# A change to a kernel

A Trainium2 kernel in Tile for eight cores. Each change is traced through the code before it is run; then its result is given, and at the end why.

## The inputs

From the reference program:

~~~python
kernel_name = 'mk_adj_ffn_d1_adj_r2_3ab2ab'
~~~

The reference program's inputs, by name, type and shape, before any split over the cores:

~~~text
x: bfloat16 [1354, 256]
adj: bfloat16 [1354, 1354]
L0_gnn_weight: bfloat16 [256, 256]
L0_gnn_bias: bfloat16 [256]
L0_ffn_router_w: bfloat16 [256, 8]
L0_ffn_router_b: bfloat16 [8]
L0_ffn_w1: bfloat16 [8, 256, 512]
L0_ffn_b1: bfloat16 [8, 512]
L0_ffn_wg: bfloat16 [8, 512, 512]
L0_ffn_bg: bfloat16 [8, 512]
L0_ffn_wv: bfloat16 [8, 512, 512]
L0_ffn_bv: bfloat16 [8, 512]
L0_ffn_w2: bfloat16 [8, 512, 256]
L0_ffn_b2: bfloat16 [8, 256]
~~~

## The kernel

This version passes the check below.

~~~python
import numpy as np
import concourse.bass as bass
from concourse import mybir
from concourse.masks import make_identity
F32 = mybir.dt.float32
BF = mybir.dt.bfloat16
ALU = mybir.AluOpType
ACT = mybir.ActivationFunctionType
GROUPS = [list(range(8))]
NTOK = 1354
D = 256
H = 512
NB = 48
BASE = NTOK - 8 * NB
DUP = 8 * 128 - BASE
CORES = ("core_a", "core_b", "hbm")
def input_shard_spec():
    e3 = (CORES, None, None)
    e2 = (CORES, None)
    return {
        "L0_ffn_w1": e3,
        "L0_ffn_wg": e3,
        "L0_ffn_wv": e3,
        "L0_ffn_w2": e3,
        "L0_ffn_b1": e2,
        "L0_ffn_bg": e2,
        "L0_ffn_bv": e2,
    }
def kernel(tc, ins, outs):
    nc = tc.nc
    out = outs[0]
    x, adj = ins["x"], ins["adj"]
    W, gb = ins["L0_gnn_weight"], ins["L0_gnn_bias"]
    rw, rb = ins["L0_ffn_router_w"], ins["L0_ffn_router_b"]
    w1, wg, wv, w2 = (ins["L0_ffn_" + k] for k in ("w1", "wg", "wv", "w2"))
    b1, bg, bv, b2 = (ins["L0_ffn_" + k] for k in ("b1", "bg", "bv", "b2"))
    with (
        tc.sbuf_pool(name="sb", bufs=1) as sb,
        tc.tile_pool(name="work", bufs=2) as wk,
        tc.psum_pool(name="pmm", bufs=4) as pmm,
        tc.psum_pool(name="py", bufs=2) as py,
        tc.psum_pool(name="pm", bufs=2) as pm,
        tc.manual_schedule(
            engines={mybir.EngineType.PE, mybir.EngineType.Activation, mybir.EngineType.DVE, mybir.EngineType.Pool}
        ),
    ):
        def T(shape, dt, name):
            return sb.tile(shape, dt, name=name)
        V, A, G, PE = nc.vector, nc.scalar, nc.gpsimd, nc.tensor
        pid = nc.sync.partition_id()
        w1s = T([128, 2, H], BF, "w1s")
        A.dma_start(out=w1s[:], in_=w1[0].rearrange("(m p) c -> p m c", p=128))
        pida = nc.scalar.partition_id()
        PB = DUP // 3
        adjs = T([128, 11, 176], BF, "adjs")
        xk = T([128, 11, D], BF, "xk")
        xA = T([128, D], BF, "xA")
        xB = T([NB, D], BF, "xB")
        Wb = T([128, 2, D], BF, "Wb")
        G.dma_start(out=Wb[:], in_=W.rearrange("(m p) c -> p m c", p=128))
        ident = T([128, 128], BF, "ident")
        make_identity(nc, ident[:])
        gbr = T([1, D], BF, "gbr")
        G.dma_start(out=gbr[:], in_=gb[:].unsqueeze(0))
        rbr = T([1, 8], BF, "rbr")
        G.dma_start(out=rbr[:], in_=rb[:].unsqueeze(0))
        G.memset(xk[0:PB, 8:11, :], 0.0)
        rowsA = adj[0:1024, :].rearrange("(k p) c -> p k c", p=128)
        rowsB = adj[BASE:NTOK, :].rearrange("(p f) c -> p f c", f=3)
        nc.sync.dma_start(out=adjs[:, 0:8, 0:128], in_=rowsA[:, :, bass.ds(pid * 128, 128)])
        A.dma_start(out=xB[:], in_=x[bass.ds(pida * NB + BASE, NB), :])
        A.dma_start(out=adjs[:, 0:8, 128:176], in_=rowsA[:, :, bass.ds(pida * NB + BASE, NB)])
        nc.sync.dma_start(out=xA[:], in_=x[bass.ds(pid * 128, 128), :])
        nc.sync.dma_start(out=adjs[:, 8:11, 0:128], in_=rowsB[:, :, bass.ds(pid * 128, 128)])
        A.dma_start(out=adjs[:, 8:11, 128:176], in_=rowsB[:, :, bass.ds(pida * NB + BASE, NB)])
        rowsX = x[0:1024, :].rearrange("(k p) c -> p k c", p=128)
        nc.sync.dma_start(out=xk[:, 0:8, :], in_=rowsX)
        late = []
        late.append(nc.sync.dma_start(out=xk[PB:128, 8:11, :], in_=x[1024:NTOK, :].rearrange("(p f) c -> p f c", f=3)))
        wgs = T([128, 4, H], BF, "wgs")
        late.append(nc.sync.dma_start(out=wgs[:], in_=wg[0].rearrange("(m p) c -> p m c", p=128)))
        wvs = T([128, 4, H], BF, "wvs")
        late.append(nc.sync.dma_start(out=wvs[:], in_=wv[0].rearrange("(m p) c -> p m c", p=128)))
        w2s = T([128, 4, D], BF, "w2s")
        late.append(nc.sync.dma_start(out=w2s[:], in_=w2[0].rearrange("(m p) c -> p m c", p=128)))
        warm = T([128, 512], BF, "warm")
        V.memset(warm[:], 0.0)
        sq0 = T([128, 1], F32, "sq0")
        V.memset(sq0[:], 1.0)
        epsc = T([128, 1], F32, "epsc")
        V.memset(epsc[:], 1e-5)
        ones = T([1, 128], BF, "ones")
        V.memset(ones[:], 1.0)
        onec = T([128, 2], BF, "onec")
        V.memset(onec[:], 1.0)
        V.memset(onec[0:PB, 1:2], 0.0)
        mean_m = T([128, 128], BF, "mean_m")
        V.memset(mean_m[:], -1.0 / D)
        ebase = T([128, 8], F32, "ebase")
        V.memset(ebase[:], float(np.e))
        iota = T([128, 8], F32, "iota")
        for e in range(8):
            V.memset(iota[:, e : e + 1], float(e))
        s_own = T([128, 2], F32, "s_own")
        s_all = T([128, 11], F32, "s_all")
        tTa = [T([128, 2, 8, 64], BF, "tTa0"), T([128, 2, 8, 64], BF, "tTa1")]
        tTb = T([128, 2, 8, NB], BF, "tTb")
        yra = T([128, 8, D], BF, "yra")
        yrb = T([128, 3, D], BF, "yrb")
        outa = T([128, 8, D], BF, "outa")
        outb = T([NB, 8, D], BF, "outb")
        def dummy(n):
            for _ in range(n):
                wp = pmm.tile([128, 512], F32, name="wp", tag="mm")
                PE.matmul(wp[:], warm[:, 0:128], warm[:], start=True, stop=True)
        with tc.collective(
            replica_groups=GROUPS,
            shared_outs=[s_all[:], tTa[0][:], tTa[1][:], tTb[:], yra[:], yrb[:, 0:2], yrb[:, 2], outa[:], outb[0:32], outb[32:NB]],
            sems=10,
        ) as cc:
            S = cc.sems
            SP_ = ((0, 128), (1, NB))
            w1T = T([128, 4, D], BF, "w1T")
            dummy(5)
            tp = pmm.tile([128, 4, D], BF, name="tp", tag="mm")
            for h in range(4):
                for m in range(2):
                    PE.transpose(tp[:, h, m * 128 : m * 128 + 128], w1s[:, m, h * 128 : h * 128 + 128], ident[:])
            wm = py.tile([128, 2, D], F32, name="wm", tag="y")
            for m in range(2):
                PE.matmul(wm[:, m, :], ident[:], Wb[:, m, :], start=True, stop=False)
                PE.matmul(wm[:, m, :], mean_m[:], Wb[:, 0, :], start=False, stop=False)
                PE.matmul(wm[:, m, :], mean_m[:], Wb[:, 1, :], start=False, stop=True)
            Whi = T([128, 2, D], BF, "Whi")
            Wlo = T([128, 2, D], BF, "Wlo")
            A.copy(w1T[:, 0:2, :], tp[:, 0:2, :])
            A.copy(Whi[:], wm[:])
            A.sqrt(sq0[:], sq0[:])
            V.tensor_copy(w1T[:, 2:4, :], tp[:, 2:4, :])
            V.tensor_tensor(Wlo[:], wm[:], Whi[:], op=ALU.subtract)
            gbp = py.tile([128, 512], F32, name="gbp", tag="y")
            dummy(2)
            PE.matmul(gbp[:, 0:D], ones[:], gbr[:], start=True, stop=True)
            sel = T([NB, 3, 8, 16], BF, "sel")
            G.tensor_copy(sel[:], ident[0:NB, 0:NB].rearrange("t (p f) -> t f p", f=3).unsqueeze(2).to_broadcast([NB, 3, 8, 16]))
            mask_ps = pm.tile([128, 3, NB], BF, name="mask_ps", tag="m")
            for f in range(3):
                PE.transpose(mask_ps[:, f, :], sel[:, f].rearrange("t e p -> t (e p)"), ident[:NB, :NB])
            mask = T([128, 3, NB], BF, "mask")
            for f in range(3):
                V.tensor_copy(mask[:, f].rearrange("q (g p) -> q g p", p=16), mask_ps[:, f].rearrange("q (p g) -> q g p", g=3))
            emask = T([128, 8], F32, "emask")
            V.tensor_reduce(emask[:], ident[:].rearrange("q (e p) -> q e p", p=16), axis=mybir.AxisListType.X, op=ALU.add)
            ms = []
            for P, xt in ((NB, xB), (128, xA)):
                st = wk.tile([128, 6], F32, name="st")
                mv = wk.tile([128, 2], F32, name="mv")
                V.bn_stats(st[:P], xt[:])
                V.bn_aggr(mv[:P], st[:P])
                ms.insert(0, mv)
            deg = pm.tile([128, 512], F32, name="deg", tag="m")
            degb = pm.tile([128, 512], F32, name="degb", tag="m")
            for i, (dg, P, o, k0, k1) in enumerate(
                ((deg, 128, 0, 0, 8), (deg, 128, 0, 8, 11), (degb, NB, 128, 0, 8), (degb, NB, 128, 8, 11))
            ):
                for k in range(k0, k1):
                    oc = onec[:, 0:1] if k < 8 else onec[:, 1:2]
                    PE.matmul(dg[:P, 0:1], adjs[:, k, o : o + P], oc, start=(k == 0), stop=(k == 10))
                dummy((2, 1, 0, 5)[i])
            q = T([128, 8], F32, "q")
            dgs = (deg, degb)
            last = None
            for c, P in SP_:
                v = V.scalar_tensor_tensor(q[:P, c : c + 1], ms[c][:P, 1:2], 1e-5, dgs[c][:P, 0:1], op0=ALU.add, op1=ALU.mult)
                last = v
                A.sqrt(q[:P, 2 + c : 3 + c], q[:P, c : c + 1])
            for c, P in SP_:
                V.reciprocal(s_own[:P, c : c + 1], q[:P, 2 + c : 3 + c])
            n = cc.remote_dma_broadcast_einops(s_all[:, 0:8], s_own[:, 0:1], remote_sem=S[0], repeat="R p f -> S p (R f)")
            n += cc.remote_dma_broadcast_einops(
                s_all[:, 8:11], s_own[:NB, 1:2], remote_sem=S[0], repeat="R (p f) o -> S (R p) (f o)", sizes={"f": 3, "o": 1}
            )
            cc.wait_inc(S[0], n, acquire=[s_all[:]])
            for d in late:
                tc.add_manual_dep(
                    d.ins,
                    last.ins.name,
                    mybir.DependencyInfo(mybir.DependencyClass.Sync, mybir.DependencyReason.DATA),
                    reason="the exchange of s goes first on the DMA queues",
                )
            xb = [T([128, D], F32, "xbA"), T([NB, D], F32, "xbB")]
            V.tensor_tensor(xb[0][:], xA[:], gbp[:, 0:D], op=ALU.add)
            V.tensor_tensor(xb[1][:], xB[:], gbp[:NB, 0:D], op=ALU.add)
            dsc = T([128, 2], F32, "dsc")
            for c, P in SP_:
                A.sqrt(q[:P, 4 + c : 5 + c], dgs[c][:P, 0:1])
                V.reciprocal(dsc[:P, c : c + 1], q[:P, 4 + c : 5 + c])
            brow = T([12, 128], BF, "brow")
            G.dma_start(out=brow[0:4, :], in_=b1.rearrange("o (k p) -> (o k) p", p=128))
            G.dma_start(out=brow[4:8, :], in_=bg.rearrange("o (k p) -> (o k) p", p=128))
            G.dma_start(out=brow[8:12, :], in_=bv.rearrange("o (k p) -> (o k) p", p=128))
            rws = T([128, 2, 8], BF, "rws")
            G.dma_start(out=rws[:], in_=rw.rearrange("(m p) c -> p m c", p=128))
            b2s = T([8, D], BF, "b2s")
            G.dma_start(out=b2s[:], in_=b2[:, :])
            ahi = T([128, 11, 176], BF, "ahi")
            alo = T([128, 11, 176], BF, "alo")
            zps = [pmm.tile([128, 512], F32, name="zps%d" % m, tag="mm") for m in range(2)]
            order = list(range(11))
            for i, k in enumerate(order):
                A.activation(ahi[:, k, :], adjs[:, k, :], ACT.Copy, scale=s_all[:, k : k + 1])
                V.scalar_tensor_tensor(
                    alo[:, k, :], adjs[:, k, :], s_all[:, k : k + 1], ahi[:, k, :], op0=ALU.mult, op1=ALU.subtract
                )
                lw = [xk[:, k, m * 128 : m * 128 + 128] for m in range(2)]
                for m in range(2):
                    PE.matmul(zps[m][:, 0:176], lw[m], ahi[:, k, :], start=(i == 0), stop=False)
                    PE.matmul(zps[m][:, 0:176], lw[m], alo[:, k, :], start=False, stop=(i == 10))
            zhi = T([128, 2, 176], BF, "zhi")
            zlo = T([128, 2, 176], BF, "zlo")
            for m in range(2):
                A.copy(zhi[:, m, :], zps[m][:, 0:176])
                V.tensor_tensor(zlo[:, m, :], zps[m][:, 0:176], zhi[:, m, :], op=ALU.subtract)
            x1 = [T([128, D], F32, "x1A"), T([NB, D], F32, "x1B")]
            tT = [T([128, 2, 128], BF, "tT0"), T([128, 2, NB], BF, "tT1")]
            thi = [T([128, D], BF, "thiA"), T([NB, D], BF, "thiB")]
            mvs = []
            yps = []
            wc = [T([128, 2, H], BF, "wc0"), T([128, 2, H], BF, "wc1")]
            fps = {}
            def fold(i, m, hs, eng=None):
                ws = (wgs, wvs)[i]
                if hs[0] == 0:
                    fps[i, m] = pmm.tile([128, 512], F32, name="ps", tag="mm")
                ps = fps[i, m]
                for h in hs:
                    PE.matmul(ps[:], w1T[:, h, m * 128 : m * 128 + 128], ws[:, h, :], start=(h == 0), stop=(h == 3))
                if eng is A:
                    A.copy(wc[i][:, m, :], ps[:])
                elif eng is V:
                    V.tensor_copy(wc[i][:, m, :], ps[:])
            fold(0, 0, [0, 1])
            for c, P in SP_:
                o = 128 * c
                yp = pm.tile([128, 512], F32, name="yp", tag="m")
                combos = [(zhi, Whi, 0), (zhi, Wlo, 0), (zhi, Whi, 1), (zhi, Wlo, 1), (zlo, Whi, 0), (zlo, Whi, 1)]
                for i, (a, b, m) in enumerate(combos):
                    PE.matmul(yp[:P, 0:D], a[:, m, o : o + P], b[:, m, :], start=(i == 0), stop=(i == 5))
                yps.append(yp)
            q2 = T([128, 6], F32, "q2")
            def add_x(c, P):
                V.scalar_tensor_tensor(x1[c][:P], yps[c][:P, 0:D], dsc[:P, c : c + 1], xb[c][:P], op0=ALU.mult, op1=ALU.add)
            def bn(c, P):
                st = wk.tile([128, 6], F32, name="st2")
                V.bn_stats(st[:P], x1[c][:P])
                return st
            def aggr(c, P, st):
                mv = T([128, 2], F32, "mvs%d" % c)
                V.bn_aggr(mv[:P], st[:P])
                A.activation(q2[:P, 3 * c + 1 : 3 * c + 2], mv[:P, 1:2], ACT.Sqrt, bias=epsc[:P])
                mvs.append(mv)
            def norm(c, P):
                V.reciprocal(q2[:P, 3 * c + 2 : 3 * c + 3], q2[:P, 3 * c + 1 : 3 * c + 2])
                V.tensor_scalar(thi[c][:P], x1[c][:P], mvs[c][:P, 0:1], q2[:P, 3 * c + 2 : 3 * c + 3], op0=ALU.subtract, op1=ALU.mult)
            def move_cols(c, dst, src, copy):
                if c == 0:
                    copy(dst[:], src[:])
                else:
                    for m in range(2):
                        copy(dst[:, m, :NB].rearrange("q (p f) -> q f p", f=3), src[:, m, :NB].rearrange("q (f p) -> q f p", p=16))
            def tpose(c, P):
                tps = pm.tile([128, 2, 128], BF, name="tps", tag="m")
                for m in range(2):
                    PE.transpose(tps[:, m, :P], thi[c][:P, m * 128 : m * 128 + 128], ident[:P, :P])
                move_cols(c, tT[c], tps, V.tensor_copy)
            def tsend(dst, src, s):
                n = cc.remote_dma_broadcast_einops(dst[:], src, remote_sem=s, repeat="R p m t -> S p m R t")
                cc.wait_inc(s, n, acquire=[dst[:]])
            bps = py.tile([128, 8], F32, name="bps", tag="y")
            bias = T([128, 8], F32, "bias")
            def biases(i):
                ws = (wgs, wvs)[i]
                for ft in range(4):
                    j = 4 * i + ft
                    for h in range(4):
                        PE.matmul(bps[:, j : j + 1], ws[:, h, ft * 128 : ft * 128 + 128], bcol[:, h : h + 1], start=(h == 0), stop=(h == 3))
                V.tensor_tensor(bias[:, 4 * i : 4 * i + 4], bps[:, 4 * i : 4 * i + 4], bcol[:, 4 + 4 * i : 8 + 4 * i], op=ALU.add)
            bcol = T([128, 12], BF, "bcol")
            bc_ps = py.tile([128, 12], BF, name="bc_ps", tag="y")
            PE.transpose(bc_ps[:], brow[:], ident[:12, :12])
            add_x(0, 128)
            aggr(0, 128, bn(0, 128))
            A.copy(bcol[:], bc_ps[:])
            fold(0, 0, [2, 3], A)
            fold(0, 1, [0, 1, 2, 3])
            add_x(1, NB)
            norm(0, 128)
            stB = bn(1, NB)
            tpose(0, 128)
            tsend(tTa[0], tT[0][:, :, 0:64], S[1])
            tsend(tTa[1], tT[0][:, :, 64:128], S[2])
            aggr(1, NB, stB)
            biases(0)
            A.copy(wc[0][:, 1, :], fps[0, 1][:])
            fold(1, 0, [0, 1, 2, 3])
            norm(1, NB)
            tpose(1, NB)
            tsend(tTb, tT[1][:], S[3])
            V.tensor_copy(wc[1][:, 0, :], fps[1, 0][:])
            sl0 = T([128, 1], F32, "sl0")
            A.activation(sl0[:], q2[:, 1:2], ACT.Silu)
            fold(1, 1, [0, 1, 2, 3], V)
            gates = [T([128, 8], BF, "gA"), T([NB, 8], BF, "gB")]
            gT = [T([8, 128], BF, "gTA"), T([8, NB], BF, "gTB")]
            diagA = T([128, 8, 128], BF, "diagA")
            gmat = T([128, 3, NB], BF, "gmat")
            def router_pool_a(c, P):
                t32 = wk.tile([128, D], F32, name="t32")
                G.tensor_scalar(t32[:P], x1[c][:P], mvs[c][:P, 0:1], q2[:P, 3 * c + 2 : 3 * c + 3], op0=ALU.subtract, op1=ALU.mult)
                tlo = wk.tile([128, D], BF, name="tlo")
                G.tensor_tensor(tlo[:P], t32[:P], thi[c][:P], op=ALU.subtract)
                return tlo
            def router_tr(c, P, tlo):
                tps = pm.tile([128, 2, 128], BF, name="tpl", tag="m")
                for m in range(2):
                    PE.transpose(tps[:, m, :P], tlo[:P, m * 128 : m * 128 + 128], ident[:P, :P])
                tTlo = wk.tile([128, 2, 128], BF, name="tTlo")
                move_cols(c, tTlo, tps, A.copy)
                return tTlo
            def router_score(c, P, tTlo):
                sp = pm.tile([128, 512], F32, name="sp", tag="m")
                PE.matmul(sp[:P, 0:8], ones[:, :P], rbr[:], start=True, stop=False)
                for i, (a, m) in enumerate([(tT[c], 0), (tT[c], 1), (tTlo, 0), (tTlo, 1)]):
                    PE.matmul(sp[:P, 0:8], a[:, m, :P], rws[:, m, :], start=False, stop=(i == 3))
                sc = wk.tile([128, 8], F32, name="sc")
                V.tensor_copy(sc[:P], sp[:P, 0:8])
                mx = wk.tile([128, 8], F32, name="mx")
                V.max(mx[:P], sc[:P])
                ix = wk.tile([128, 8], mybir.dt.uint32, name="ix")
                V.max_index(ix[:P], mx[:P], sc[:P])
                ixf = wk.tile([128, 2], F32, name="ixf")
                G.tensor_copy(ixf[:P], ix[:P, 0:2])
                ex = wk.tile([128, 8], F32, name="ex")
                G.tensor_scalar(ex[:P], sc[:P], mx[:P, 0:1], None, op0=ALU.subtract)
                G.tensor_tensor(ex[:P], ebase[:P], ex[:P], op=ALU.pow)
                m1 = wk.tile([128, 8], F32, name="m1")
                m2 = wk.tile([128, 8], F32, name="m2")
                G.tensor_scalar(m1[:P], iota[:P], ixf[:P, 0:1], None, op0=ALU.is_equal)
                G.tensor_scalar(m2[:P], iota[:P], ixf[:P, 1:2], None, op0=ALU.is_equal)
                G.tensor_tensor(m1[:P], m1[:P], m2[:P], op=ALU.add)
                G.tensor_tensor(m1[:P], m1[:P], ex[:P], op=ALU.mult)
                return ex, m1
            def router_gate(c, P, ex, m1):
                sm = wk.tile([128, 2], F32, name="sm")
                V.tensor_reduce(sm[:P, 0:1], ex[:P], axis=mybir.AxisListType.X, op=ALU.add)
                V.reciprocal(sm[:P, 1:2], sm[:P, 0:1])
                V.tensor_scalar(gates[c][:P], m1[:P], sm[:P, 1:2], None, op0=ALU.mult)
                if c == 0:
                    G.tensor_tensor(
                        diagA[:],
                        ident[:].unsqueeze(1).to_broadcast([128, 8, 128]),
                        gates[0][:].unsqueeze(2).to_broadcast([128, 8, 128]),
                        op=ALU.mult,
                    )
            def router_gt(c, P):
                gp = pm.tile([8, 128], BF, name="gp", tag="m")
                PE.transpose(gp[:, :P], gates[c][:P], ident[:P, :P])
                if c == 0:
                    V.tensor_copy(gT[0][:], gp[:])
                else:
                    V.tensor_copy(gT[1][:].rearrange("e (f p) -> e f p", p=16), gp[:, :NB].rearrange("e (p f) -> e f p", f=3))
            def router_gmat():
                gq = pm.tile([128, 3, 8], F32, name="gq", tag="m")
                for f in range(3):
                    PE.matmul(gq[:, f, :], sel[:, f].rearrange("t e p -> t (e p)"), gates[1][:], start=True, stop=True)
                gm = T([128, 3, 8], F32, "gm")
                V.tensor_tensor(gm[:], gq[:], emask[:].unsqueeze(1).to_broadcast([128, 3, 8]), op=ALU.mult)
                gc = T([128, 3], F32, "gc")
                V.tensor_reduce(gc[:], gm[:], axis=mybir.AxisListType.X, op=ALU.add)
                G.tensor_tensor(gmat[:], mask[:], gc[:].unsqueeze(2).to_broadcast([128, 3, NB]), op=ALU.mult)
            tloA = router_pool_a(0, 128)
            tloB = router_pool_a(1, NB)
            ysa = [T([128, 4, D], BF, "ysa0"), T([128, 4, D], BF, "ysa1")]
            ysb = T([128, 3, D], BF, "ysb")
            def hid(gated, rhs, N, ft, mid=None):
                gps = pmm.tile([128, 512], F32, name="gps", tag="mm")
                vps = pmm.tile([128, 512], F32, name="vps", tag="mm")
                for ps, w in ((gps, wc[0]), (vps, wc[1])):
                    if mid and ps is vps:
                        mid()
                    for m in range(2):
                        PE.matmul(ps[:, 0:N], w[:, m, ft * 128 : ft * 128 + 128], rhs[:, m, :], start=(m == 0), stop=(m == 1))
                sg = wk.tile([128, 512], BF, name="sg")
                A.activation(sg[:, 0:N], gps[:, 0:N], ACT.Silu, bias=bias[:, ft : ft + 1])
                V.scalar_tensor_tensor(
                    gated[:, ft, :], vps[:, 0:N], bias[:, 4 + ft : 5 + ft], sg[:, 0:N], op0=ALU.add, op1=ALU.mult
                )
            def ymm(cols, dst, eng):
                yp = py.tile([128, D], F32, name="yps", tag="y")
                for ft in range(4):
                    PE.matmul(yp[:], cols(ft), w2s[:, ft, :], start=(ft == 0), stop=(ft == 3))
                (A.copy if eng is A else V.tensor_copy)(dst, yp[:])
            gt = [T([128, 4, 512], BF, "gt0"), T([128, 4, 512], BF, "gt1"), T([128, 4, 8 * NB], BF, "gt2")]
            rh = [t[:].rearrange("p m r t -> p m (r t)") for t in (tTa[0], tTa[1], tTb)]
            def ya(g, f, eng):
                ymm(lambda ft: gt[g][:, ft, f:512:4], ysa[g][:, f, :], eng)
            def yb(f, eng):
                ymm(lambda ft: gt[2][:, ft, f : 8 * NB : 3], ysb[:, f, :], eng)
            def a2a(dst, src, s):
                return cc.remote_dma_broadcast_einops(dst, src, remote_sem=s, rearrange="R (S p) f d -> S (p f) R d")
            resA = T([128, D], BF, "resA")
            resB = T([NB, D], BF, "resB")
            def finish(cp, c, lo, hi, res, dst, s):
                V.tensor_tensor(res[lo:hi], cp[lo:hi, 0:D], x1[c][lo:hi], op=ALU.add)
                n = cc.remote_dma_broadcast_einops(dst[lo:hi], res[lo:hi], remote_sem=s, repeat="R p d -> S p R d")
                cc.wait_inc(s, n, acquire=[dst[lo:hi]])
            def combine_a():
                cp = pm.tile([128, 512], F32, name="cp", tag="m")
                PE.matmul(cp[:, 0:D], gT[0][:], b2s[:], start=True, stop=False)
                for e in range(8):
                    PE.matmul(cp[:, 0:D], diagA[:, e, :], yra[:, e, :], start=False, stop=(e == 7))
                finish(cp, 0, 0, 128, resA, outa, S[7])
            hid(gt[0], rh[0], 512, 0, lambda: biases(1))
            hid(gt[0], rh[0], 512, 1)
            hid(gt[0], rh[0], 512, 2)
            tTloA = router_tr(0, 128, tloA)
            hid(gt[0], rh[0], 512, 3)
            ra = router_score(0, 128, tTloA)
            hid(gt[1], rh[1], 512, 0)
            tTloB = router_tr(1, NB, tloB)
            ya(0, 0, A)
            hid(gt[1], rh[1], 512, 1)
            rb_ = router_score(1, NB, tTloB)
            ya(0, 1, A)
            hid(gt[1], rh[1], 512, 2)
            ya(0, 2, A)
            ya(0, 3, V)
            n = a2a(yra[0:64], ysa[0][:], S[4])
            hid(gt[1], rh[1], 512, 3)
            router_gate(0, 128, *ra)
            hid(gt[2], rh[2], 8 * NB, 0)
            ya(1, 0, A)
            ya(1, 1, V)
            ya(1, 2, A)
            ya(1, 3, V)
            n += a2a(yra[64:128], ysa[1][:], S[4])
            cc.wait_inc(S[4], n, acquire=[yra[:]])
            router_gt(0, 128)
            hid(gt[2], rh[2], 8 * NB, 1)
            router_gate(1, NB, *rb_)
            hid(gt[2], rh[2], 8 * NB, 2)
            hid(gt[2], rh[2], 8 * NB, 3)
            router_gt(1, NB)
            combine_a()
            yb(0, A)
            router_gmat()
            yb(1, V)
            n = cc.remote_dma_broadcast_einops(yrb[:, 0:2], ysb[:, 0:2], remote_sem=S[5], rearrange="R (S p) f d -> S (R p) f d")
            cc.wait_inc(S[5], n, acquire=[yrb[:, 0:2]])
            yb(2, A)
            n = cc.remote_dma_broadcast_einops(yrb[:, 2], ysb[:, 2], remote_sem=S[6], rearrange="R (S p) d -> S (R p) d")
            cc.wait_inc(S[6], n, acquire=[yrb[:, 2]])
            cp0 = pm.tile([128, 512], F32, name="cp0", tag="m")
            cp1 = pm.tile([128, 512], F32, name="cp1", tag="m")
            PE.matmul(cp0[:32, 0:D], gT[1][:, 0:32], b2s[:], start=True, stop=False)
            PE.matmul(cp1[:NB, 0:D], gT[1][:], b2s[:], start=True, stop=False)
            dummy(2)
            for f in range(2):
                PE.matmul(cp0[:32, 0:D], gmat[:, f, 0:32], yrb[:, f, :], start=False, stop=(f == 1))
            PE.matmul(cp1[:NB, 0:D], gmat[:, 2, :], yrb[:, 2, :], start=False, stop=True)
            finish(cp0, 1, 0, 32, resB, outb, S[8])
            finish(cp1, 1, 32, NB, resB, outb, S[9])
        r0 = DUP // NB
        b0 = DUP % NB
        r1 = BASE + r0 * NB
        nc.sync.dma_start(out=out[0:1024, :].rearrange("(r p) d -> p r d", p=128), in_=outa[:])
        nc.sync.dma_start(
            out=out[r1 + NB : NTOK, :].rearrange("(r b) d -> b r d", b=NB)[0:32], in_=outb[0:32, r0 + 1 : 8, :]
        )
        nc.scalar.dma_start(out=out[1024 : r1 + 32, :], in_=outb[b0:32, r0, :])
        nc.scalar.dma_start(out=out[r1:NTOK, :].rearrange("(r b) d -> b r d", b=NB)[32:NB], in_=outb[32:NB, r0:8, :])
~~~

## The check

Each version is built for the chip and then run in the instruction-level simulator with its race detector on. The run must end, and the outputs must be finite and agree with the reference within bounds. A version can fail by a data race, a semaphore race, a deadlock, NaN or inf, wrong values, a read of memory that it has not written, or a refusal by the build. The simulator fills memory that was never written with NaN and refuses most reads of bytes that still belong to an earlier tile. Tile gives a tile its slot at its first write; tiles of one tag take their slots in the order in which the code first writes them, while other ready work may be reordered; a deadlock over slots is found when the kernel is built.

## Change 1, to the kernel above

~~~diff
--- before.py
+++ after.py
@@ -109,6 +109,9 @@
         yrb = T([128, 3, D], BF, "yrb")
         outa = T([128, 8, D], BF, "outa")
         outb = T([NB, 8, D], BF, "outb")
+        def behind(dma, first, why):
+            info = mybir.DependencyInfo(mybir.DependencyClass.Sync, mybir.DependencyReason.DATA)
+            tc.add_manual_dep(dma.ins, first.ins.name, info, reason=why)
         def dummy(n):
             for _ in range(n):
                 wp = pmm.tile([128, 512], F32, name="wp", tag="mm")
@@ -133,24 +136,15 @@
                 PE.matmul(wm[:, m, :], mean_m[:], Wb[:, 1, :], start=False, stop=True)
             Whi = T([128, 2, D], BF, "Whi")
             Wlo = T([128, 2, D], BF, "Wlo")
+            A.sqrt(sq0[:], sq0[:])
             A.copy(w1T[:, 0:2, :], tp[:, 0:2, :])
             A.copy(Whi[:], wm[:])
-            A.sqrt(sq0[:], sq0[:])
             V.tensor_copy(w1T[:, 2:4, :], tp[:, 2:4, :])
-            V.tensor_tensor(Wlo[:], wm[:], Whi[:], op=ALU.subtract)
             gbp = py.tile([128, 512], F32, name="gbp", tag="y")
             dummy(2)
             PE.matmul(gbp[:, 0:D], ones[:], gbr[:], start=True, stop=True)
             sel = T([NB, 3, 8, 16], BF, "sel")
             G.tensor_copy(sel[:], ident[0:NB, 0:NB].rearrange("t (p f) -> t f p", f=3).unsqueeze(2).to_broadcast([NB, 3, 8, 16]))
-            mask_ps = pm.tile([128, 3, NB], BF, name="mask_ps", tag="m")
-            for f in range(3):
-                PE.transpose(mask_ps[:, f, :], sel[:, f].rearrange("t e p -> t (e p)"), ident[:NB, :NB])
-            mask = T([128, 3, NB], BF, "mask")
-            for f in range(3):
-                V.tensor_copy(mask[:, f].rearrange("q (g p) -> q g p", p=16), mask_ps[:, f].rearrange("q (p g) -> q g p", g=3))
-            emask = T([128, 8], F32, "emask")
-            V.tensor_reduce(emask[:], ident[:].rearrange("q (e p) -> q e p", p=16), axis=mybir.AxisListType.X, op=ALU.add)
             ms = []
             for P, xt in ((NB, xB), (128, xA)):
                 st = wk.tile([128, 6], F32, name="st")
@@ -158,6 +152,7 @@
                 V.bn_stats(st[:P], xt[:])
                 V.bn_aggr(mv[:P], st[:P])
                 ms.insert(0, mv)
+            V.tensor_tensor(Wlo[:], wm[:], Whi[:], op=ALU.subtract)
             deg = pm.tile([128, 512], F32, name="deg", tag="m")
             degb = pm.tile([128, 512], F32, name="degb", tag="m")
             for i, (dg, P, o, k0, k1) in enumerate(
@@ -166,7 +161,7 @@
                 for k in range(k0, k1):
                     oc = onec[:, 0:1] if k < 8 else onec[:, 1:2]
                     PE.matmul(dg[:P, 0:1], adjs[:, k, o : o + P], oc, start=(k == 0), stop=(k == 10))
-                dummy((2, 1, 0, 5)[i])
+                dummy((2, 1, 0, 4)[i])
             q = T([128, 8], F32, "q")
             dgs = (deg, degb)
             last = None
@@ -182,12 +177,7 @@
             )
             cc.wait_inc(S[0], n, acquire=[s_all[:]])
             for d in late:
-                tc.add_manual_dep(
-                    d.ins,
-                    last.ins.name,
-                    mybir.DependencyInfo(mybir.DependencyClass.Sync, mybir.DependencyReason.DATA),
-                    reason="the exchange of s goes first on the DMA queues",
-                )
+                behind(d, last, "the exchange of s goes first on the DMA queues")
             xb = [T([128, D], F32, "xbA"), T([NB, D], F32, "xbB")]
             V.tensor_tensor(xb[0][:], xA[:], gbp[:, 0:D], op=ALU.add)
             V.tensor_tensor(xb[1][:], xB[:], gbp[:NB, 0:D], op=ALU.add)
@@ -203,6 +193,9 @@
             G.dma_start(out=rws[:], in_=rw.rearrange("(m p) c -> p m c", p=128))
             b2s = T([8, D], BF, "b2s")
             G.dma_start(out=b2s[:], in_=b2[:, :])
+            mask_ps = pm.tile([128, 3, NB], BF, name="mask_ps", tag="m")
+            for f in range(3):
+                PE.transpose(mask_ps[:, f, :], sel[:, f].rearrange("t e p -> t (e p)"), ident[:NB, :NB])
             ahi = T([128, 11, 176], BF, "ahi")
             alo = T([128, 11, 176], BF, "alo")
             zps = [pmm.tile([128, 512], F32, name="zps%d" % m, tag="mm") for m in range(2)]
@@ -218,6 +211,11 @@
                     PE.matmul(zps[m][:, 0:176], lw[m], alo[:, k, :], start=False, stop=(i == 10))
             zhi = T([128, 2, 176], BF, "zhi")
             zlo = T([128, 2, 176], BF, "zlo")
+            mask = T([128, 3, NB], BF, "mask")
+            for f in range(3):
+                V.tensor_copy(mask[:, f].rearrange("q (g p) -> q g p", p=16), mask_ps[:, f].rearrange("q (p g) -> q g p", g=3))
+            emask = T([128, 8], F32, "emask")
+            V.tensor_reduce(emask[:], ident[:].rearrange("q (e p) -> q e p", p=16), axis=mybir.AxisListType.X, op=ALU.add)
             for m in range(2):
                 A.copy(zhi[:, m, :], zps[m][:, 0:176])
                 V.tensor_tensor(zlo[:, m, :], zps[m][:, 0:176], zhi[:, m, :], op=ALU.subtract)
@@ -411,9 +409,10 @@
             resA = T([128, D], BF, "resA")
             resB = T([NB, D], BF, "resB")
             def finish(cp, c, lo, hi, res, dst, s):
-                V.tensor_tensor(res[lo:hi], cp[lo:hi, 0:D], x1[c][lo:hi], op=ALU.add)
+                done = V.tensor_tensor(res[lo:hi], cp[lo:hi, 0:D], x1[c][lo:hi], op=ALU.add)
                 n = cc.remote_dma_broadcast_einops(dst[lo:hi], res[lo:hi], remote_sem=s, repeat="R p d -> S p R d")
                 cc.wait_inc(s, n, acquire=[dst[lo:hi]])
+                return done
             def combine_a():
                 cp = pm.tile([128, 512], F32, name="cp", tag="m")
                 PE.matmul(cp[:, 0:D], gT[0][:], b2s[:], start=True, stop=False)
@@ -464,16 +463,17 @@
             cp1 = pm.tile([128, 512], F32, name="cp1", tag="m")
             PE.matmul(cp0[:32, 0:D], gT[1][:, 0:32], b2s[:], start=True, stop=False)
             PE.matmul(cp1[:NB, 0:D], gT[1][:], b2s[:], start=True, stop=False)
-            dummy(2)
             for f in range(2):
                 PE.matmul(cp0[:32, 0:D], gmat[:, f, 0:32], yrb[:, f, :], start=False, stop=(f == 1))
             PE.matmul(cp1[:NB, 0:D], gmat[:, 2, :], yrb[:, 2, :], start=False, stop=True)
             finish(cp0, 1, 0, 32, resB, outb, S[8])
-            finish(cp1, 1, 32, NB, resB, outb, S[9])
+            last = finish(cp1, 1, 32, NB, resB, outb, S[9])
         r0 = DUP // NB
         b0 = DUP % NB
         r1 = BASE + r0 * NB
-        nc.sync.dma_start(out=out[0:1024, :].rearrange("(r p) d -> p r d", p=128), in_=outa[:])
+        nc.sync.dma_start(out=out[0:512, :].rearrange("(r p) d -> p r d", p=128), in_=outa[:, 0:4])
+        d = nc.sync.dma_start(out=out[512:1024, :].rearrange("(r p) d -> p r d", p=128), in_=outa[:, 4:8])
+        behind(d, last, "the last exchange goes first on the DMA queues")
         nc.sync.dma_start(
             out=out[r1 + NB : NTOK, :].rearrange("(r b) d -> b r d", b=NB)[0:32], in_=outb[0:32, r0 + 1 : 8, :]
         )
~~~

### Trace

1. The hunks in order.
 - `behind(dma, first, why)` is added; it wraps `tc.add_manual_dep`.
 - `A.sqrt(sq0...)` moves ahead of the two `A.copy` lines. It touches `sq0` only.
 - `Wlo` moves from before `gbp` to after the `bn_stats` loop (`wm`, pool `py`, tag "y").
 - `mask_ps` (pool `pm`, tag "m", bufs=2) and its transposes move to after the `b2s` DMA. The `mask` copies and `emask` move to after the k loop.
 - The last degree filler goes from 5 to 4, and the tail `dummy(2)` goes (tag "mm", bufs=4).
 - The `late` loop calls `behind`.
 - `finish` returns its DVE instruction. `last` is rebound to the second one of chunk B.
 - The store of `outa` is split in two; the second half gets a manual dependency on `last`.

2. `A.sqrt(sq0[:], sq0[:])` now runs first of its group. Who writes `sq0`? `V.memset(sq0[:], 1.0)` does, well before the collective. The operand is in SBUF and nothing else reads `sq0`. The two copies after it use Copy, which the Trainium skill's ScalarE page lists as filler in every table set, so values do not depend on which set is active. Nothing is left open here.

3. `V.tensor_tensor(Wlo[:], wm[:], Whi[:], ...)` runs later on DVE. Could `wm` be overwritten first? The tag "y" order is `wm`, `gbp`, `bps`, `bc_ps`, with 2 slots. `gbp` takes the second slot and does not need `wm` released. `bps` needs one freed slot; its first matmul is in `biases(0)`, and `bc_ps` is first written by a transpose before that. Both come after `yp`, whose combos read `Wlo`. The release of `wm` therefore lies earlier on every path. On DVE the new predecessors are `bn_stats`/`bn_aggr` on `xB` and `xA`, which wait only for load DMAs that are not in `late`. `Whi` comes from `A.copy`, which waits on `wm` only. No wait points back to `Wlo`.

4. Does the later `Wlo` stall PE into a cycle? The PE work that comes next is `dummy(2)`, `gbp` and the degree matmuls with their fillers. Those need `warm`, `ones`, `gbr`, `adjs` and `onec`. The degree columns need slots of tag "m", and `deg` and `degb` are now its first two tiles, so both slots are fresh. None needs `Wlo`.

5. Tag "m", run by hand. Before: `mask_ps`, `deg`, `degb`, `yp0`, `yp1`. After: `deg` (slot 0), `degb` (slot 1), `mask_ps`, `yp0`, `yp1`, `tps`... Question: can the transposes into `mask_ps` wait for a release that itself waits on PE behind them? `deg` is read by the DVE `scalar_tensor_tensor` with `dgs[0]` and by `A.sqrt(q[:P, 4 + c : 5 + c], dgs[c]...)` at c=0. Both stand in the code before the transposes.
 ACT order is: sqrt into column 2, sqrt into column 3, column 4, column 5, and then the `ahi` activations. The column-4 sqrt waits only for its ACT predecessors and the finished matmuls of `deg`, whose stop is at k==10, already past on PE. So slot 0 is released without any later PE instruction. `mask_ps` gets it.

6. Next, `yp0` needs slot 1, released after the column-5 sqrt. `yp1` needs the slot of `mask_ps`, released by the three `V.tensor_copy(mask...)` lines. Those stand on DVE after 11 `alo` operations and before `zlo`. Each `alo` needs `ahi` (ACT) and `s_all` (the exchange). The first trip k=0, middle k=5 and last k=10 need no tile of tag "m". The copies need only transposes that precede the zps matmuls on PE. PE finishes `yp0` only after `zhi`/`zlo`, and DVE does the mask copies ahead of `zlo` and of `add_x(1,NB)`, which reads `yp1`, so DVE does not wait on `yp1` before the mask copies. From `yp0` on, the order of tag "m" is as before: `tps` for A needs `yp0` read by `add_x(0,128)`, and `tps` for B needs `yp1` read by `add_x(1,NB)`, both ahead on DVE. No cycle forms.

7. Moved reads and writes. `sel` is still written by `G.tensor_copy` before the exchange, so the later transposes read written bytes. Their outputs are 48 bf16 at byte offsets 0, 96 and 192: even counts, 4-byte starts, so every pair is an aligned word as the PSUM page asks. The mask copies read all three runs. `mask` and `emask` are read only in `router_gmat`, far below. `emask` reads `ident`, built at the start. Could the transposes clear bits an open group needs? `mask_ps` has its own bank after release, and the zps groups are in pool `pmm`. No partial sum is hit.

8. Fillers. `dummy(4)` and the dropped `dummy(2)` write tiles nobody reads. Each takes a "mm" slot that PE alone uses, so fewer of them remove waits. With `dummy(2)` gone, `cp0` and `cp1` keep their own two "m" tiles and flags: start on the `b2s` matmul, stop at f==1 and at the `yrb[:, 2, :]` matmul. The matmuls still wait on `yrb` through the `acquire` of S[5] and S[6].

9. `behind(d, last, ...)` in the `late` loop passes `last` while it still names the `scalar_tensor_tensor` for c=1. The later rebinding happens after the call, and `first` is an argument, so no late binding occurs. The edge has the same class and reason as before.

10. `finish` returns the DVE result, so `.ins.name` exists in the same way as for `v`. The first two calls drop it. No semaphore count changes: S[7], S[8] and S[9] each keep one broadcast and one wait with `n`.

11. The store. `out[0:512]` with p=128 gives [128, 4, 256] against `outa[:, 0:4]`, [128, 4, 256]; `out[512:1024]` pairs with `outa[:, 4:8]`. Row r*128+p maps to r = 0..3 and 4..7, so all 1024 rows are covered once. The two DRAM ranges are disjoint and both read `outa` after the `acquire` of S[7].
 Could the edge to `last` hang? `last` is a DVE add that reads `cp1` and `x1[1]`; it waits on S[6] through `yrb` and on no store. Even if SP places the second half ahead of other transfers, `last` and its local chain need nothing stored in `out`. The remote send of `resB` likewise depends on `last`, not on the store. An edge between an instruction outside the collective and one inside already exists in the `late` edges, whose DMAs are issued before the collective opens.

12. Weighing: no fault was met. The riskiest new access is `mask_ps` taking the bank of `deg` in the middle of the scaling stage. It is closed by the column-4 `A.sqrt` of `dgs[0]` standing before it, and the next handover by the mask copies standing before `zlo` on DVE. The forecast is that the version builds without a slot cycle and gives the same values.

Verdict before the run: it passes the check (chance of passing: 91 in 100).

### Result

The version passed the check.

## Why change 1 passed

A near version deadlocked:

~~~text
concourse.bass_interp.DeadlockException: Deadlock detected!
Tile degb_238 (needed by I-256, InstMatmult from kernel.py::166) is waiting for a slot of tag 'm' of pool 'pm' (bufs=2); all of that tag's slots are held by deg_237, mask_ps_224.
If the tiles on a line above must be live at the same time, raise bufs= for their tag or give some of them another tag.
Core 0, ins I-140, InstDMACopy from kernel.py::79 deadlocked waiting for instruction I-278, InstTensorScalarPtr from kernel.py::172 to complete in instruction I-140
Core 0, ins I-142, InstDMACopy from kernel.py::81 deadlocked waiting for instruction I-278, InstTensorScalarPtr from kernel.py::172 to complete in instruction I-142
[cut]
~~~

From that version to this one:

~~~diff
--- before.py
+++ after.py
@@ -146,7 +146,4 @@
             sel = T([NB, 3, 8, 16], BF, "sel")
             G.tensor_copy(sel[:], ident[0:NB, 0:NB].rearrange("t (p f) -> t f p", f=3).unsqueeze(2).to_broadcast([NB, 3, 8, 16]))
-            mask_ps = pm.tile([128, 3, NB], BF, name="mask_ps", tag="m")
-            for f in range(3):
-                PE.transpose(mask_ps[:, f, :], sel[:, f].rearrange("t e p -> t (e p)"), ident[:NB, :NB])
             ms = []
             for P, xt in ((NB, xB), (128, xA)):
@@ -197,4 +194,7 @@
             b2s = T([8, D], BF, "b2s")
             G.dma_start(out=b2s[:], in_=b2[:, :])
+            mask_ps = pm.tile([128, 3, NB], BF, name="mask_ps", tag="m")
+            for f in range(3):
+                PE.transpose(mask_ps[:, f, :], sel[:, f].rearrange("t e p -> t (e p)"), ident[:NB, :NB])
             ahi = T([128, 11, 176], BF, "ahi")
             alo = T([128, 11, 176], BF, "alo")
~~~

Tag "m" of pool `pm` has two slots, and a slot is handed on only when every access to its earlier tile is done. The version writes `deg` and `degb` first, so both get fresh slots. `mask_ps` comes third and waits for `deg`, whose last reader is the column-4 `A.sqrt(q[:P, 4 + c : 5 + c], dgs[c][:P, 0:1])`. That line stands before the moved transposes and needs no later PE work. `yp0` then follows `degb`, and `yp1` follows `mask_ps`, whose `V.tensor_copy(mask...)` readers wait only for transposes already issued and for the `alo` work ahead of them on DVE.

The near version kept the transposes before the degree matmuls while the mask copies already stood after the k loop. The message names the result: `degb` needs a slot, and `deg_237` and `mask_ps_224` hold both. `mask_ps` is freed only by copies that DVE reaches after the `alo` loop, which needs `s_all`, hence the degree of both chunks, hence `degb`. `deg` does not free either: its column-4 sqrt stands on ACT behind the column-3 sqrt, which needs `degb`. I-278, for which I-140 and I-142 wait, is likely `last`. In the starting kernel the mask copies stood before the `bn_stats` loop, so `mask_ps` was freed early.

On a chip. No chip run of this version is shown, and a pass in the simulator leaves that open.

The trace in hindsight. The forecast was right. Steps 5 and 6 decided it: the order `deg`, `degb`, `mask_ps`, `yp0`, `yp1`, with each release traced to a reader that waits on no later PE instruction. Step 3 gives the order of tag "y" by the `py.tile` lines; by first write it is `wm`, `gbp`, `bc_ps`, `bps`, since the transpose into `bc_ps` precedes `biases(0)`, and its conclusion holds for that order too. In step 8 only the filler tiles are PE's alone: the "mm" slots also hold tiles such as `tp` and `zps`, which ACT and DVE read. The last sentence of step 11 is true of code order only: the `late` DMAs stand before the collective, but they are held for the `last` of the degree stage, which is inside it, and the split store stands after the collective, so the case is the opposite side. The conclusion holds, since nothing in `last`'s chain reads `out`. The pass settles that the new edge does not hang the simulated run.

To carry over. When a tile's write and its reads are moved separately across other tiles of a two-slot tag, list the tag's first writes in order, and check that each slot's last reader does not wait on the tile that needs the slot.
